# A change to a kernel

A Trainium2 kernel in raw Bass. Each change is traced through the code before it is run; then its result is given, and at the end why.

## The kernel

This version passes the check below. Parts that the changes do not touch are left out, as marked.

~~~python
import numpy as np
from contextlib import ExitStack
import concourse.bass as bass
# ... lines 4 to 9 stand in the diff
BIG = 1.0e30
EPS = 1e-5
T = 8
BE = 128 * T
W = 64
class Sizes:
    def __init__(self, n, e):
        self.n = n
        self.e = e
        self.blocks = -(-e // BE)
        self.blocks += self.blocks % 2
        self.tiles = -(-(n + 1 + W) // 128)
        self.nc = self.tiles * 128
        self.idle = n + 1
        self.smax = W + self.blocks + -(-(n + 1) // W) + 3
        assert self.idle + W <= self.nc and self.smax <= 512
class At:
    def __init__(self, i, c):
        self.i, self.c = i, c
    def __add__(self, d):
        return At(self.i, self.c + d)
    def __sub__(self, d):
        return At(self.i, self.c - d)
    @property
    def slot(self):
        return self.c % 3
    def times(self, k, add):
        return self.i * k + (self.c // 3 * k + add)
    def value(self):
        return self.i * 3 + self.c
def gnn_program(nc, z, a):
    ctx = ExitStack()
    with ctx:
        build(nc, z, a, ctx)
def build(nc, z, a, ctx):
    B, NCOL, NT, SM = z.blocks, z.nc, z.tiles, z.smax
    N = z.n
    def sb(name, shape, dt=F32):
        return ctx.enter_context(nc.sbuf_tensor(name, shape, dt))
    def pb(name, shape, dt=F32):
        return ctx.enter_context(nc.psum_tensor(name, shape, dt))
    def sem(name):
        return ctx.enter_context(nc.semaphore(name))
# ... lines 53 to 59 stand in the diff
    bd16 = sb("bd16", [128, T * 64])
    wkvq = sb("wkvq", [65, 3, 192])
    bd32 = sb("bd32", [128, 3, 256])
    wskip = sb("wskip", [65, 3, 64])
# ... lines 64 to 69 stand in the diff
    bf = sb("bf", [128, SM])
    tbl = sb("tbl", [128, 2, SM], I32)
    ntr = sb("ntr", [128, 1], I32)
    fl = sb("fl", [1, 2, B], I32)
    flf = sb("flf", [1, 2, B])
    wi = sb("wi", [1, 2, B], I32)
    pe_ = sb("pe_", [1, 4, B + 1])
    pcol = sb("pcol", [128, 2, 2])
    cmp_ = sb("cmp_", [128, 2, SM])
    dlh = sb("dlh", [128, 2, 128])
    ones = sb("ones", [128, 128])
# ... lines 81 to 125 stand in the diff
    def op(k, f, *waits):
        count[k] += 1
        def run(e):
            for s, v in waits:
                e.wait_ge(s, v)
            f(e).then_inc(done[k], 1)
        queue[k].append(run)
        return done[k], count[k]
    def dma(k, s, n, f, *waits):
        def run(e):
            for q, v in waits:
                e.wait_ge(q, v)
            f(e).then_inc(s, 16)
        queue[k].append(run)
        return s, n
    def last(k):
        return done[k], count[k]
    s_w = sem("s_w")
    nw = [0]
    def load(out, src, k="S"):
        nw[0] += 16
        dma(k, s_w, nw[0], lambda e, out=out, src=src: e.dma_start(out, src))
# ... lines 148 to 151 left out
    x_t = dma("S", s_x, 16, lambda e: e.dma_start(XR[:, :, :], a["x"].rearrange("(t p) c -> p t c", p=128)))
    dma("A", s_fl, 16, lambda e: e.dma_start(fl[:, 0, :], a["dst_first"]))
    fl_t = dma("A", s_fl, 32, lambda e: e.dma_start(fl[:, 1, :], a["dst_last"]))
    zb = op("V", lambda e: e.memset(bd16[:, :], 0.0))
    zb2 = op("V", lambda e: e.memset(bd32[:, :, :], 0.0))
    queue["S"].append(lambda e: e.wait_ge(*zb2))
    load(w1[0:64, :], a["W1"][0:64, :])
    load(w1[64:65, :], row(a["b1"], 1))
# ... lines 160 to 163 left out
    for l in range(3):
        for m, c in enumerate("kvq"):
            load(wkvq[0:64, l, 64 * m:64 * m + 64], a[f"W{c}{l}"])
            load(wkvq[64:65, l, 64 * m:64 * m + 64], row(a[f"b{c}{l}"], 1))
# ... lines 168 to 170 left out
        load(wskip[64:65, l, :], row(a[f"bs{l}"], 1))
    load(pra[:, :], a["prelu"].rearrange("(a m) -> a m", a=1).to_broadcast([64, 1]))
    w_t = (s_w, nw[0])
    op("G", lambda e: e.memset(ident[:, :], 0.0))
    op("G", lambda e: e.memset(cmat[:, :], 0.0))
    op("G", lambda e: e.memset(e0[:, :], 0.0))
    g0 = op("G", lambda e: e.memset(ones[:, :], 1.0))
    op("G", lambda e: e.affine_select(out=ident[:, :], in_=ident[:, :], compare_op=ALU.not_equal, fill=1.0,
                                      base=0, pattern=[[-1, 128]], channel_multiplier=1), g0)
    op("G", lambda e: e.affine_select(out=cmat[:, :], in_=cmat[:, :], compare_op=ALU.not_equal, fill=1.0,
                                      base=-127, pattern=[[128, W]], channel_multiplier=1))
# ... lines 182 to 188 stand in the diff
    v = op("V", lambda e: e.tensor_scalar(wi[:, 1, :], wi[:, 0, :], 6, None, ALU.arith_shift_right), v)
    v = op("V", lambda e: e.memset(pe_[:, :, :], 0.0), v)
    v = op("V", lambda e: e.memset(pe_[:, 3, :], 1.0), v)
    v = op("V", lambda e: e.tensor_copy(pe_[:, 0, 0:B], wi[:, 1, :]), v)
    v = op("V", lambda e: e.tensor_scalar(pe_[:, 0, 0:B], pe_[:, 0, 0:B], 1.0, None, ALU.add), v)
    v = op("V", lambda e: e.tensor_tensor_scan(pe_[:, 1, 1:B + 1], pe_[:, 3, 0:B], pe_[:, 0, 0:B], 0.0,
                                               ALU.mult, ALU.add), v)
    v = op("V", lambda e: e.scalar_tensor_tensor(pe_[:, 2, 0:B], pe_[:, 1, 0:B], -float(W), flf[:, 0, :],
                                                 ALU.mult, ALU.add), v)
    v = op("V", lambda e: e.tensor_tensor(pe_[:, 0, 0:B - 1], pe_[:, 2, 1:B], pe_[:, 2, 0:B - 1], ALU.subtract), v)
    v = op("V", lambda e: e.memset(pe_[:, 0, B - 1:B], 0.0), v)
    HB = B // 2
    for k in range(2):
        op("P", lambda e, k=k: e.matmul(pQ[0:HB, k:k + 1], pe_[:, 1, 1 + k:B + 1:2], ones[0:1, 0:1],
                                        start=True, stop=True), v, g_t)
        op("P", lambda e, k=k: e.matmul(pQ[0:HB, 2 + k:3 + k], pe_[:, 0, k:B:2], ones[0:1, 0:1],
                                        start=True, stop=True))
    p = op("P", lambda e: e.matmul(pQ[:, 4:5], ones[0:1, :], flf[:, 0, 0:1], start=True, stop=True))
    v = op("V", lambda e: e.tensor_copy(pcol[0:HB, :, :], pQ[0:HB, 0:4].rearrange("p (a b) -> p a b", a=2)), p)
    f0 = sb("f0", [128, 1])
    op("V", lambda e: e.tensor_copy(f0[:, :], pQ[:, 4:5]))
    for k in range(2):
        op("V", lambda e, k=k: e.tensor_scalar(cmp_[0:HB, k, :], iof[0:HB, :], pcol[0:HB, 0, k:k + 1], None,
                                               ALU.is_ge), v)
        v2 = op("V", lambda e, k=k: e.tensor_scalar(dlh[0:HB, k, :], ones[0:HB, :], pcol[0:HB, 1, k:k + 1], None,
                                                    ALU.mult))
    for k in range(2):
        op("P", lambda e, k=k: e.matmul(pS[:, 0:SM], ones[0:HB, :], cmp_[0:HB, k, :],
                                        start=k == 0, stop=k == 1), v2)
    for k in range(2):
        p = op("P", lambda e, k=k: e.matmul(pG[:, 0:SM], dlh[0:HB, k, :], cmp_[0:HB, k, :],
                                            start=k == 0, stop=k == 1))
    idle = float(z.idle)
    v = op("V", lambda e: e.scalar_tensor_tensor(bf[:, :], iof[:, :], float(W), pG[:, 0:SM], ALU.mult, ALU.add), p)
    v = op("V", lambda e: e.tensor_scalar(bf[:, :], bf[:, :], f0[:, 0:1], idle, ALU.add, ALU.min), v)
    v3 = op("V", lambda e: e.tensor_scalar(cmp_[:, 0, :], pS[:, 0:SM], float(B), idle, ALU.is_ge, ALU.mult), v)
# ... lines 225 to 247 stand in the diff
        s = op("A", lambda e: e.activation(st[:, 2, :], st[:, 1, :], ACT.Sqrt), v)
# ... lines 249 to 255 stand in the diff
            for j in range(m):
                w = [v, g_t] if c < 2 else [evs[c - 2]]
                pt = op("P", lambda e, c=c, j=j: e.transpose(bank[c % 2][0:64, 128 * j:128 * j + 128],
                                                             WK[:, 4 * c + j, :], ident[:, :]), *w)
            evs.append(op("A", lambda e, c=c, m=m: e.activation(
                hT[0:64, 512 * c:512 * c + 128 * m], bank[c % 2][0:64, 0:128 * m], ACT.Relu), pt))
# ... lines 262 to 270 stand in the diff
            for j in range(m):
                w = [evs[c // 2]] + ([free[c - 2]] if c >= 2 else [w_t])
                pt = op("P", lambda e, c=c, j=j: e.matmul(
# ... lines 274 to 293 stand in the diff
            n = min(512, NCOL - 512 * c)
            sl = slice(512 * c, 512 * c + n)
            wc = slice(0, n)
            buf = fbuf[:, 0, 0:n]
            buf2 = fbuf[:, 1, 0:n]
# ... lines 299 to 309 stand in the diff
            if kind == "mean":
                v = op("V", lambda e, buf=buf, sl=sl: e.tensor_scalar(hT[0:64, sl], buf, 0.0, None, ALU.max), v)
            elif kind == "mid":
                v = op("V", lambda e, buf=buf, buf2=buf2: e.tensor_scalar(buf2, buf, 0.0, pra[:, 0:1], ALU.min,
                                                                         ALU.mult), v)
                v = op("V", lambda e, buf=buf, buf2=buf2, sl=sl: e.scalar_tensor_tensor(
                    hT[0:64, sl], buf, 0.0, buf2, ALU.max, ALU.add), v)
            else:
                v = op("V", lambda e, buf=buf, sl=sl: e.tensor_copy(hT[0:64, sl], buf), v)
            op("V", lambda e, sl=sl: e.memset(acc[:, sl], 0.0))
            evs.append(v)
        return evs
    def add_rows(evs):
        bank = [pE[0], pE[1]]
        out = []
        for c in range(-(-NT // 8)):
            m = min(8, NT - 8 * c)
            for j in range(m):
                t = 8 * c + j
                w = [evs[t // 4]] + ([out[c - 2]] if c >= 2 else [])
                pt = op("P", lambda e, c=c, j=j, t=t: e.transpose(bank[c % 2][:, 64 * j:64 * j + 64],
                                                                  hT[0:64, 128 * t:128 * t + 128],
                                                                  ident[0:64, 0:64]), *w)
            out.append(op("V", lambda e, c=c, m=m: e.tensor_tensor(
                XR[:, 8 * c:8 * c + m, :], XR[:, 8 * c:8 * c + m, :],
                bank[c % 2][:, 0:64 * m].rearrange("p (t c) -> p t c", t=m), ALU.add), pt))
        return out
    spare = sem("spare")
    def edge_pass(name, kind, l, heads, start, qtab, kvtab, eat, ready):
# ... lines 339 to 360 stand in the diff
        s_g = [sem(f"{name}_g{u}") for u in range(3)]
        stage = {k: {o[2:]: o[0] for o in order[k]} for k in order}
        pos = {k: {o[2:]: n for n, o in enumerate(order[k])} for k in order}
# ... lines 364 to 371 stand in the diff
            e.sem_inc(spare, 1)
        def ge16(e, sems, per, s):
            e.wait_ge(sems[s.slot], s.times(16 * per, 16 * per))
        def v_O(e, s):
            u = s.slot
            ge16(e, s_i, 1, s)
            after(e, "P", "agg7", s - 3)
            return e.scalar_tensor_tensor(
                O[u][:, :, :], sdn[u][:, T:2 * T].unsqueeze(2).to_broadcast([128, T, W]),
                bf[:, bass.ds(s.value(), 1)],
                iof[:, 0:W].unsqueeze(1).to_broadcast([128, T, W]), ALU.subtract, ALU.is_equal)
# ... lines 383 to 389 stand in the diff
            if isinstance(s.i, int) and s.i == 0 and s.c == 0:
                return e.memset(cont[u][:, :], 0.0)
            return e.tensor_scalar(cont[u][:, :], sdn[before][:, 2 * T - 1:2 * T],
                                   bf[:, bass.ds(s.value(), 1)], None, ALU.is_equal)
        def v_kj(e, s):
            u = s.slot
            ge16(e, s_g, T, s)
            after(e, "P", "e1", s)
            after(e, "V", "alpha", s - 1)
            return e.tensor_tensor(kj[:, :, :], G[u][:, :, 0:64],
                                   pE[u][:, :].rearrange("p (j c) -> p j c", c=64), ALU.add)
        def v_vj(e, s):
            u = s.slot
            return e.tensor_tensor(vj[u][:, :, :], G[u][:, :, 64:128],
# ... lines 404 to 410 stand in the diff
            after(e, "V", "prod", s)
            return e.tensor_reduce(al[u][:, 0:H * T].rearrange("p (h j) -> p j h", h=H),
                                   kj[:, :, :].rearrange("p j (h c) -> p j h c", h=H), AX.X, ALU.add)
# ... lines 414 to 469 stand in the diff
            else:
# ... lines 471 to 478 stand in the diff
            if att:
                after(e, "V", "vj", s - 3)
                return e.matmul(pE[u][:, 0:256], ea[u][:, 0:128], bd32[:, l, :], start=True, stop=True)
            after(e, "A", "relu", s - 3)
            return e.matmul(pE[u][:, :], ea[u][:, 0:128], bd16[:, :], start=True, stop=False)
        def p_e1(e, s):
            u = s.slot
            return e.matmul(pE[u][:, 256:512], ea[u][:, 128:256], bd32[:, l, :], start=True, stop=True)
# ... lines 487 to 505 stand in the diff
            hold(e)
            return e.transpose(pAT[0:H * T, :], al[u][:, 0:H * T], ident[:, :])
        def p_Fb(e, s):
            after(e, "V", "scan", s)
            hold(e)
            return e.transpose(pFb[:, 0:H * T], Fs[0:H * T, :], ident[0:H * T, 0:H * T])
        def p_Mn(e, s, j):
# ... lines 513 to 526 stand in the diff
            if j == 0:
                if att:
                    after(e, "V", "vals", s)
                else:
# ... lines 531 to 581 stand in the diff
                    table[k][part](e, s, int(o[2 + len(part):])).then_inc(prog[k], 1)
# ... lines 583 to 589 stand in the diff
                    e.wait_ge(*w)
# ... lines 591 to 612 stand in the diff
                after(e, "A", "tb", s - 3)
                for h in range(2):
                    e.dma_start(dr[u][T * h:T * h + T, :],
                                a["dr"][bass.ds(b, 1)].rearrange("a p c -> (a p) c")).then_inc(s_l[u], 16)
        def sync(e):
            for w in ready:
# ... lines 619 to 626 stand in the diff
            ge16(e, s_i, 1, s)
            hold(e)
            after(e, "V", "vj", s - 3)
            hold(e)
            for j in range(T):
                e.indirect_dma_start(G[u][:, j, :], None, kvtab,
                                     bass.IndirectOffsetOnAxis(ap=sdn[u][:, j:j + 1], axis=0)).then_inc(s_g[u], 16)
        def pool(e):
            for w in ready:
# ... lines 636 to 643 stand in the diff
        queue["S"].append(sync)
# ... lines 645 to 662 stand in the diff
    o1 = dma("S", s_o, 16, lambda e: e.dma_start(
        a["out"][0:128 * full, :].rearrange("(t p) c -> p t c", p=128), XR[:, 0:full, :]), out[-1])
    if N % 128:
        o1 = dma("S", s_o, 32, lambda e: e.dma_start(a["out"][128 * full:N, :], XR[0:N % 128, full, :]))
    queue["S"].append(lambda e: e.wait_ge(*o1))
    block = ctx.enter_context(nc.Block())
    @block.sync
    def _(e):
        for f in queue["S"]:
            f(e)
    @block.gpsimd
    def _(e):
        for f in queue["G"]:
            f(e)
    @block.scalar
    def _(e):
        for f in queue["A"]:
# ... lines 680 to 685 left out
    def _(e):
        for f in queue["P"]:
            f(e)
def layout(x, src, dst, edge_attr_16, edge_attr_32, z):
# ... lines 690 to 695 left out
    s[:z.e] = src
# ... lines 697 to 702 left out
    out["sdn"] = np.ascontiguousarray(np.concatenate([s3, d3, nx], axis=1).transpose(0, 2, 1))
# ... lines 704 to 716 left out
def arrays_of(inputs, z):
    out = layout(*(np.asarray(inputs[k]) for k in ("x", "src", "dst", "edge_attr_16", "edge_attr_32")), z)
# ... lines 719 to 725 left out
def kernel(**inputs):
    import concourse.bacc as bacc
    from concourse.bass_utils import run_bass_kernel_spmd
    z = Sizes(inputs["x"].shape[0], inputs["src"].shape[0])
    arrays = arrays_of(inputs, z)
    nc = bacc.Bacc("TRN2", target_bir_lowering=False, num_devices=1)
    a = {k: nc.dram_tensor(f"in_{k}", v.shape, mybir.dt.from_np(v.dtype), kind="ExternalInput").ap()
         for k, v in arrays.items()}
    a["out"] = nc.dram_tensor("out_0", (z.n, 64), F32, kind="ExternalOutput").ap()
# ... lines 735 to 737 left out
~~~

## The check

Each version is built for the chip and then run in the instruction-level simulator with its race detector on. The run must end, and the outputs must be finite and agree with the reference within bounds. A version can fail by a data race, a semaphore race, a deadlock, NaN or inf, wrong values, a read of memory that it has not written, or a refusal by the build. The simulator fills memory that was never written with NaN and refuses most reads of bytes that still belong to an earlier tile.

## Change 1, to the kernel above

~~~diff
--- before.py
+++ after.py
@@ -4,6 +4,7 @@
 from concourse import mybir
 F32 = mybir.dt.float32
 I32 = mybir.dt.int32
+BF16 = mybir.dt.bfloat16
 ALU = mybir.AluOpType
 ACT = mybir.ActivationFunctionType
 AX = mybir.AxisListType
@@ -53,7 +54,8 @@
     XR = sb("XR", [128, NT, 64])
     WK = sb("WK", [128, NT, 64])
     hT = sb("hT", [65, NCOL])
-    acc = sb("acc", [128, NCOL])
+    acc = sb("acc", [66, NCOL])
+    SQ = sb("SQ", [128, NT, 64])
     st = sb("st", [128, 4, NT])
     w1 = sb("w1", [65, 64])
     wr = sb("wr", [65, 64])
@@ -64,6 +66,9 @@
     pra = sb("pra", [64, 1])
     ident = sb("ident", [128, 128])
     cmat = sb("cmat", [128, W])
+    cmb = sb("cmb", [128, W], BF16)
+    idb = sb("idb", [128, 128], BF16)
+    sel = sb("sel", [66, 2, 64])
     e0 = sb("e0", [64, 1])
     ioi = sb("ioi", [128, SM], I32)
     iof = sb("iof", [128, SM])
@@ -81,45 +86,52 @@
     n3 = sb("n3", [1, 2, SM])
     fbuf = sb("fbuf", [64, 2, 512])
     stg = sb("stg", [128, 2, 4, 192])
+    stq = sb("stq", [128, 2, 4, 192], BF16)
+    rq = sb("rq", [128, 4, 64])
     G = [sb(f"G{u}", [128, T, 128]) for u in range(3)]
     sdn = [sb(f"sdn{u}", [128, 3 * T], I32) for u in range(3)]
     ea = [sb(f"ea{u}", [128, 256]) for u in range(3)]
     dr = [sb(f"dr{u}", [16, 128], I32) for u in range(3)]
-    qw = [sb(f"qw{u}", [W, 64]) for u in range(3)]
+    qw = [sb(f"qw{u}", [W, 192], BF16) for u in range(3)]
     O = [sb(f"O{u}", [128, T, W]) for u in range(3)]
-    OTs = [sb(f"OTs{u}", [W, T, 128]) for u in range(3)]
+    Ob = [sb(f"Ob{u}", [128, T, W], BF16) for u in range(3)]
+    OTs = [sb(f"OTs{u}", [W, T, 128], BF16) for u in range(3)]
     kj = sb("kj", [128, T, 64])
     vj = [sb(f"vj{u}", [128, T, 64]) for u in range(3)]
-    vals = [sb(f"vals{u}", [128, T, 128]) for u in range(3)]
+    vals = [sb(f"vals{u}", [128, T, 66]) for u in range(3)]
     al = [sb(f"al{u}", [128, 2 * T]) for u in range(3)]
     tb = [sb(f"tb{u}", [16, 128]) for u in range(3)]
-    flg = sb("flg", [16, 128])
+    flg = [sb(f"flg{u}", [16, 128]) for u in range(3)]
     Fs = sb("Fs", [16, 128])
-    fw = [sb(f"fw{u}", [128, T, 4]) for u in range(3)]
+    fw = [sb(f"fw{u}", [128, T, 8], BF16) for u in range(3)]
     cont = [sb(f"cont{u}", [128, 1]) for u in range(3)]
-    cr = sb("cr", [128, 4])
+    cr = sb("cr", [128, 8], BF16)
+    fm = sb("fm", [128, T, 2])
     pbm = sb("pbm", [W, T + 1])
     X = sb("X", [W, 2, T + 1])
-    Mm = sb("Mm", [W, 4])
+    Mm = sb("Mm", [W, 2])
+    Mb = sb("Mb", [W, 8], BF16)
+    X1 = sb("X1", [W, 2, T + 1])
+    d1 = sb("d1", [128, T, 2])
     df = sb("df", [W, 2])
-    fb = sb("fb", [W, 128])
+    fb = sb("fb", [W, 66])
     dd = sb("dd", [128, T, 2])
     pE = [pb(f"pE{u}", [128, T * 64]) for u in range(3)]
-    pOT = pb("pOT", [W, T * 128])
+    pOT = pb("pOT", [W, T * 128], BF16)
+    pY = pb("pY", [128, 512])
     pQ = pb("pQ", [128, 512])
-    pY = pOT[:, 0:512]
     pS = pb("pS", [128, 512])
     pG = pb("pG", [128, 512])
     pAT = pS[0:16, 0:128]
     pFb = pS[:, 128:144]
-    pMn = pS[0:W, 160:160 + 4 * (T + 1)]
-    pMe = pS[:, 200:200 + 4 * T]
-    pFac = pG[:, 64:65]
-    def dram(name, shape):
-        return nc.dram_tensor(name, shape, F32, kind="Internal").ap()
-    PT = dram("PT", [NCOL, 64])
+    pMn = pS[0:W, 160:160 + 5 * (T + 1)]
+    pMe = pS[:, 256:256 + 5 * T]
+    pFac = pG[0:66, 64:65]
+    def dram(name, shape, dt=F32):
+        return nc.dram_tensor(name, shape, dt, kind="Internal").ap()
+    PT = dram("PT", [NCOL, 192], BF16)
     KV = [dram(f"KV{l}", [NCOL, 128]) for l in range(3)]
-    QT = [dram(f"QT{l}", [NCOL, 64]) for l in range(3)]
+    QT = [dram(f"QT{l}", [NCOL, 192], BF16) for l in range(3)]
     queue = {k: [] for k in "VAPGS"}
     done = {k: sem(f"done_{k}") for k in "VAPG"}
     count = dict.fromkeys("VAPG", 0)
@@ -182,7 +194,17 @@
     op("G", lambda e: e.affine_select(out=e0[:, :], in_=e0[:, :], compare_op=ALU.not_equal, fill=1.0,
                                       base=0, pattern=[[1, 1]], channel_multiplier=1))
     op("G", lambda e: e.iota(ioi[:, :], pattern=[[1, SM]], base=0, channel_multiplier=0))
+    op("G", lambda e: e.memset(sel[:, :, :], 1.0))
+    gs = last("G")
+    op("G", lambda e: e.affine_select(out=sel[:, 0, :], in_=sel[:, 0, :], compare_op=ALU.is_equal, fill=0.0,
+                                      base=-64, pattern=[[0, 64]], channel_multiplier=1), gs)
+    op("G", lambda e: e.affine_select(out=sel[:, 1, :].rearrange("p (a b) -> p a b", a=2),
+                                      in_=sel[:, 1, :].rearrange("p (a b) -> p a b", a=2),
+                                      compare_op=ALU.is_equal, fill=0.0,
+                                      base=-64, pattern=[[-1, 2], [0, 32]], channel_multiplier=1), gs)
     g_t = last("G")
+    op("V", lambda e: e.tensor_copy(cmb[:, :], cmat[:, :]), g_t)
+    op("V", lambda e: e.tensor_copy(idb[:, :], ident[:, :]), g_t)
     io_t = op("V", lambda e: e.tensor_copy(iof[:, :], ioi[:, :]), g_t)
     op("V", lambda e: e.tensor_copy(flf[:, :, :], fl[:, :, :]), fl_t)
     v = op("V", lambda e: e.tensor_tensor(wi[:, 0, :], fl[:, 1, :], fl[:, 0, :], ALU.subtract))
@@ -225,23 +247,23 @@
     v = op("V", lambda e: e.tensor_tensor(bf[:, :], bf[:, :], cmp_[:, 0, :], ALU.max), v3)
     op("V", lambda e: e.tensor_copy(tbl[:, 1, :], bf[:, :]), v)
     op("V", lambda e: e.tensor_scalar(tbl[:, 0, :], pS[:, 0:SM], float(B - 1), None, ALU.min))
-    v = op("V", lambda e: e.tensor_scalar(n3[:, 0, :], iof[0:1, :], 3.0, 2.0, ALU.mult, ALU.add))
+    v = op("V", lambda e: e.tensor_scalar(n3[:, 0, :], iof[0:1, :], 3.0, 3.0, ALU.mult, ALU.add))
     v = op("V", lambda e: e.tensor_scalar(n3[:, 0, :], n3[:, 0, :], pe_[:, 1, B:B + 1], None, ALU.is_le), v)
     v = op("V", lambda e: e.tensor_reduce(n3[:, 1, 0:1], n3[:, 0, :], AX.X, ALU.add), v)
     t_t = op("V", lambda e: e.tensor_copy(ntr[0:1, :], n3[:, 1, 0:1]), v)
     op("V", lambda e: e.memset(hT[64:65, :], 1.0))
     op("V", lambda e: e.memset(pMe, 0.0))
-    op("V", lambda e: e.memset(flg[:, :], 0.0))
     op("V", lambda e: e.memset(acc[:, :], 0.0))
     for u in range(3):
-        op("V", lambda e, u=u: e.memset(vals[u][:, :, 64:128], 1.0))
+        op("V", lambda e, u=u: e.memset(flg[u][:, :], 0.0))
+        op("V", lambda e, u=u: e.memset(vals[u][:, :, 64:66], 1.0))
     def norm_rows(xt):
         bank = [pQ, pY]
         v = op("V", lambda e: e.tensor_reduce(st[:, 0, :], XR[:, :, :], AX.X, ALU.add), xt)
         v = op("V", lambda e: e.tensor_scalar(st[:, 0, :], st[:, 0, :], 1.0 / 64, None, ALU.mult), v)
         v = op("V", lambda e: e.tensor_tensor(WK[:, :, :], XR[:, :, :], st[:, 0, :].unsqueeze(2).to_broadcast(
             [128, NT, 64]), ALU.subtract), v)
-        sq = acc[:, 0:NT * 64].rearrange("p (t c) -> p t c", c=64)
+        sq = SQ[:, :, :]
         v = op("V", lambda e: e.tensor_tensor(sq, WK[:, :, :], WK[:, :, :], ALU.mult), v)
         v = op("V", lambda e: e.tensor_reduce(st[:, 1, :], sq, AX.X, ALU.add), v)
         v = op("V", lambda e: e.tensor_scalar(st[:, 1, :], st[:, 1, :], 1.0 / 64, EPS, ALU.mult, ALU.add), v)
@@ -249,7 +271,6 @@
         v = op("V", lambda e: e.reciprocal(st[:, 3, :], st[:, 2, :]), s)
         v = op("V", lambda e: e.tensor_tensor(WK[:, :, :], WK[:, :, :], st[:, 3, :].unsqueeze(2).to_broadcast(
             [128, NT, 64]), ALU.mult), v)
-        op("V", lambda e: e.memset(acc[:, 0:NT * 64], 0.0))
         evs = []
         for c in range(-(-NT // 4)):
             m = min(4, NT - 4 * c)
@@ -262,9 +283,10 @@
         return evs
     s_t = [sem(f"s_t{l}") for l in range(2)]
     nt = [0, 0]
-    def tables(evs, lhs_n, weights, outs):
+    def tables(evs, lhs_n, weights, kv, qt):
         bank = [pE[0], pE[1]]
-        free = []
+        free, qs = [], []
+        nt0 = nt[0]
         for c in range(-(-NT // 2)):
             m = min(2, NT - 2 * c)
             g = (c // 2) % 2
@@ -274,20 +296,37 @@
                     bank[c % 2][:, lhs_n * j:lhs_n * j + lhs_n], hT[:, 256 * c + 128 * j:256 * c + 128 * j + 128],
                     weights, start=True, stop=True), *w)
             w = [pt] + ([(s_t[g], nt[g])] if c % 2 == 0 and nt[g] else [])
+            if c % 2 == 0 and len(qs) > 1:
+                w.append(qs[-2])
             ev = op("A", lambda e, c=c, m=m, g=g: e.activation(
                 stg[:, g, 2 * (c % 2):2 * (c % 2) + m, 0:lhs_n],
                 bank[c % 2][:, 0:lhs_n * m].rearrange("p (t c) -> p t c", t=m), ACT.Copy), *w)
             free.append(ev)
             if c % 2 == 1 or 2 * c + m >= NT:
                 t0, tn = 4 * (c // 2), min(4, NT - 4 * (c // 2))
-                for tab, c0, cn in outs:
+                if kv is not None:
                     nt[g] += 16
-                    dma("S", s_t[g], nt[g], lambda e, tab=tab, t0=t0, tn=tn, g=g, c0=c0, cn=cn: e.dma_start(
-                        tab[128 * t0:128 * (t0 + tn), :].rearrange("(t p) c -> p t c", p=128),
-                        stg[:, g, 0:tn, c0:c0 + cn]), ev)
+                    dma("S", s_t[g], nt[g], lambda e, t0=t0, tn=tn, g=g: e.dma_start(
+                        kv[128 * t0:128 * (t0 + tn), :].rearrange("(t p) c -> p t c", p=128),
+                        stg[:, g, 0:tn, 0:128]), ev)
+                src = stg[:, g, 0:tn, lhs_n - 64:lhs_n]
+                hi, mi, lo = (stq[:, g, 0:tn, 64 * k:64 * k + 64] for k in range(3))
+                rr = rq[:, 0:tn, :]
+                w = [ev] + ([(s_t[g], nt[g] - 16 * (kv is not None))] if c > 3 or nt0 else [])
+                v = op("V", lambda e, a=hi, b=src: e.tensor_copy(a, b), *w)
+                v = op("V", lambda e, a=rr, b=src, c_=hi: e.tensor_tensor(a, b, c_, ALU.subtract), v)
+                v = op("V", lambda e, a=mi, b=rr: e.tensor_copy(a, b), v)
+                v = op("V", lambda e, a=lo, b=rr, c_=mi: e.tensor_tensor(a, b, c_, ALU.subtract), v)
+                qs.append(v)
+                nt[g] += 16
+                dma("S", s_t[g], nt[g], lambda e, t0=t0, tn=tn, g=g: e.dma_start(
+                    qt[128 * t0:128 * (t0 + tn), :].rearrange("(t p) c -> p t c", p=128),
+                    stq[:, g, 0:tn, :]), v)
         return [(s_t[0], nt[0]), (s_t[1], nt[1])]
-    def fold(kind, l, vt):
+    def fold(kind, l, rows):
         bank = [pQ, pY]
+        bank2 = [pE[1], pE[2]]
+        vt = op("V", lambda e: e.memset(pbm[:, :], 0.0))
         evs = []
         lhs = wr[:, :] if kind == "mean" else wskip[:, l, :]
         for c in range(-(-NCOL // 512)):
@@ -299,11 +338,15 @@
             w = [w_t, vt] if c < 2 else [evs[c - 2]]
             pt = op("P", lambda e, c=c, sl=sl, n=n: e.matmul(bank[c % 2][0:64, 0:n], lhs, hT[:, sl],
                                                              start=True, stop=True), *w)
+            pd = op("P", lambda e, c=c, sl=sl, n=n: e.matmul(bank2[c % 2][0:64, 0:n], sel[0:rows, rows - 65, :],
+                                                             acc[0:rows, sl], start=True, stop=True))
             v = last("V")
             if kind == "mean":
-                v = op("V", lambda e, sl=sl, buf=buf: e.tensor_scalar(buf, acc[64:128, sl], 1.0, None, ALU.max), vt, v)
+                v = op("V", lambda e, c=c, n=n, buf=buf: e.tensor_scalar(buf, bank2[c % 2][0:64, 0:n], 1.0, None,
+                                                                         ALU.max), vt, v, pd)
             else:
-                v = op("V", lambda e, sl=sl, buf=buf: e.tensor_scalar(buf, acc[64:128, sl], 1e-16, None, ALU.add), vt, v)
+                v = op("V", lambda e, c=c, n=n, buf=buf: e.tensor_scalar(buf, bank2[c % 2][0:64, 0:n], 1e-16, None,
+                                                                         ALU.add), vt, v, pd)
             v = op("V", lambda e, buf=buf: e.reciprocal(buf, buf), v)
             v = op("V", lambda e, buf=buf, sl=sl: e.tensor_tensor(buf, acc[0:64, sl], buf, ALU.mult), v)
             v = op("V", lambda e, buf=buf, c=c, n=n: e.tensor_tensor(buf, buf, bank[c % 2][0:64, 0:n], ALU.add), v, pt)
@@ -339,22 +382,25 @@
         H, C = heads, 64 // heads
         scale = 1.0 / float(np.sqrt(np.float32(C)))
         att = kind == "att"
+        AR = 64 + H
         if att:
             order = {
-                "V": ["B flag", "B scan", "A O", "A last", "A cont", "B fw", "B cr", "A kj", "B pbm", "B X",
-                      "B Mm", "B df", "A vj", "A prod", "B d", "A alpha", "B vals", "B facc", "B acc"],
-                "P": ["B aT", "A e0", "A e1", "B Fb"] + [f"A OT{m}" for m in range(T)]
-                     + [f"B Mn{j}" for j in range(T + 1)] + [f"A q{j}" for j in range(T)]
-                     + [f"B Me{j}" for j in range(T)] + ["B fac"] + [f"B agg{j}" for j in range(T)],
-                "A": ["A tb", "A OTs", "B fb", "B w"],
+                "V": ["B scan", "A O", "C facc", "C acc", "B fm", "B fhi", "B flo", "B cr", "A kj", "B pbm",
+                      "B X1", "B X", "B Mm", "B Mhi", "B Mlo", "B df", "A vj", "B d1", "B d", "A prod",
+                      "A alpha", "B vals", "A last", "A cont", "A flag"],
+                "P": ["B Fb", "A e0", "A e1"] + [f"A OT{m}" for m in range(T)]
+                     + [f"B Mn{j}" for j in range(T + 1)] + [f"A q{j}" for j in range(3 * T)]
+                     + [f"B Me{j}" for j in range(T)] + ["A aT", "B fac"] + [f"B agg{j}" for j in range(T)],
+                "A": ["A tb", "A Ob", "A OTs", "B fb", "B fbw", "B w"],
             }
         else:
             order = {
-                "V": ["A O", "B acc"],
+                "V": ["A O", "C acc"],
                 "P": [f"A OT{m}" for m in range(T)] + [f"B agg{j}" for j in range(T)]
-                     + ["A e0"] + [f"A q{j}" for j in range(T)],
-                "A": ["A OTs", "A relu"],
+                     + ["A e0"] + [f"A q{j}" for j in range(3 * T)],
+                "A": ["A Ob", "A OTs", "A relu"],
             }
+        lead = {"A": 1, "B": 0, "C": -1}
         prog = {k: sem(f"{name}_{k}") for k in "VPA"}
         s_i = [sem(f"{name}_i{u}") for u in range(3)]
         s_l = [sem(f"{name}_l{u}") for u in range(3)]
@@ -364,8 +410,8 @@
         K = {k: len(order[k]) for k in order}
         NL = 4 if att else 2
         def val(k, o, s):
-            t1 = s + 1 if stage[k][o] == "B" else s
-            return (t1 + 3).times(3 * K[k], 0) + (t1.c % 3) * K[k] + pos[k][o] + 1
+            t4 = s + (4 - lead[stage[k][o]])
+            return t4.times(3 * K[k], 0) + (t4.c % 3) * K[k] + pos[k][o] + 1
         def after(e, k, o, s):
             e.wait_ge(prog[k], val(k, o, s))
         def hold(e):
@@ -383,7 +429,7 @@
         def v_last(e, s):
             u = s.slot
             after(e, "P", f"Mn{T}", s - 3)
-            return e.tensor_tensor(fw[u][:, :, H:H + 1], sdn[u][:, T:2 * T].unsqueeze(2),
+            return e.tensor_tensor(fw[u][:, :, 2 * H:2 * H + 1], sdn[u][:, T:2 * T].unsqueeze(2),
                                    sdn[u][:, 2 * T:3 * T].unsqueeze(2), ALU.not_equal)
         def v_cont(e, s):
             u, before = s.slot, (s - 1).slot
@@ -404,7 +450,7 @@
                                    pE[u][:, :].rearrange("p (j c) -> p j c", c=64), ALU.add)
         def v_prod(e, s):
             after(e, "V", "kj", s)
-            after(e, "P", "q7", s)
+            after(e, "P", "q23", s)
             return e.tensor_tensor(kj[:, :, :], kj[:, :, :], pQ[:, :].rearrange("p (j c) -> p j c", c=64), ALU.mult)
         def v_alpha(e, s):
             u = s.slot
@@ -414,56 +460,79 @@
         def v_flag(e, s):
             u = s.slot
             after(e, "A", "tb", s)
-            after(e, "V", "scan", s - 1)
-            return e.tensor_tensor(flg[0:H * T, 1:128], tb[u][0:H * T, 0:127], tb[u][0:H * T, 1:128], ALU.subtract)
+            return e.tensor_tensor(flg[u][0:H * T, 1:128], tb[u][0:H * T, 0:127], tb[u][0:H * T, 1:128],
+                                   ALU.subtract)
         def v_scan(e, s):
+            u = s.slot
             after(e, "V", "flag", s)
             after(e, "P", "aT", s)
-            return e.tensor_tensor_scan(Fs[0:H * T, :], flg[0:H * T, :], pAT[0:H * T, :], -BIG, ALU.add, ALU.max)
-        def v_fw(e, s):
+            return e.tensor_tensor_scan(Fs[0:H * T, :], flg[u][0:H * T, :], pAT[0:H * T, :], -BIG, ALU.add, ALU.max)
+        def v_fm(e, s):
             u = s.slot
             after(e, "P", "Fb", s)
             after(e, "V", "last", s)
-            return e.tensor_tensor(fw[u][:, :, 0:H], pFb[:, 0:H * T].rearrange("p (h j) -> p j h", h=H),
-                                   fw[u][:, :, H:H + 1].to_broadcast([128, T, H]), ALU.mult)
+            return e.tensor_tensor(fm[:, :, 0:H], pFb[:, 0:H * T].rearrange("p (h j) -> p j h", h=H),
+                                   fw[u][:, :, 2 * H:2 * H + 1].to_broadcast([128, T, H]), ALU.mult)
+        def v_fhi(e, s):
+            after(e, "V", "fm", s)
+            return e.tensor_copy(fw[s.slot][:, :, 0:H], fm[:, :, 0:H])
+        def v_flo(e, s):
+            u = s.slot
+            after(e, "V", "fhi", s)
+            return e.tensor_tensor(fw[u][:, :, H:2 * H], fm[:, :, 0:H], fw[u][:, :, 0:H], ALU.subtract)
+        NM = 2 * H + 1
+        pmn = pMn[:, 0:(T + 1) * NM].rearrange("p (j h) -> p j h", h=NM)
+        pme = pMe[:, 0:T * NM].rearrange("p (j h) -> p j h", h=NM)
         def v_cr(e, s):
             u = s.slot
             after(e, "V", "cont", s)
-            return e.tensor_scalar(cr[:, 0:H + 1], pMe[:, (T - 1) * (H + 1):T * (H + 1)], cont[u][:, 0:1], None,
-                                   ALU.mult)
-        pmn = pMn[:, 0:(T + 1) * (H + 1)].rearrange("p (j h) -> p j h", h=H + 1)
-        pme = pMe[:, 0:T * (H + 1)].rearrange("p (j h) -> p j h", h=H + 1)
+            return e.tensor_scalar(cr[:, 0:NM], pme[:, T - 1, :], cont[u][:, 0:1], None, ALU.mult)
         def v_pbm(e, s):
             after(e, "P", f"Mn{T}", s)
-            after(e, "V", "X", s - 1)
-            return e.tensor_scalar(pbm[:, :], pmn[:, :, H], -1.0, BIG, ALU.add, ALU.mult)
+            return e.tensor_scalar(pbm[:, :], pmn[:, :, 2 * H], -1.0, BIG, ALU.add, ALU.mult)
+        def v_X1(e, s):
+            after(e, "V", "pbm", s)
+            return e.tensor_tensor(X1[:, 0:H, :], pmn[:, :, 0:H].rearrange("p j h -> p h j"),
+                                   pbm[:, :].unsqueeze(1).to_broadcast([W, H, T + 1]), ALU.add)
         def v_X(e, s):
-            after(e, "V", "pbm", s)
-            return e.tensor_tensor(X[:, 0:H, :], pmn[:, :, 0:H].rearrange("p j h -> p h j"),
-                                   pbm[:, :].unsqueeze(1).to_broadcast([W, H, T + 1]), ALU.add)
+            after(e, "V", "X1", s)
+            return e.tensor_tensor(X[:, 0:H, :], pmn[:, :, H:2 * H].rearrange("p j h -> p h j"),
+                                   X1[:, 0:H, :], ALU.add)
         def v_Mm(e, s):
             after(e, "V", "X", s)
             return e.tensor_reduce(Mm[:, 0:H], X[:, 0:H, :], AX.X, ALU.max)
+        def v_Mhi(e, s):
+            after(e, "V", "Mm", s)
+            return e.tensor_copy(Mb[:, 0:H], Mm[:, 0:H])
+        def v_Mlo(e, s):
+            after(e, "V", "Mhi", s)
+            return e.tensor_tensor(Mb[:, H:2 * H], Mm[:, 0:H], Mb[:, 0:H], ALU.subtract)
         def v_df(e, s):
-            after(e, "V", "Mm", s)
+            after(e, "A", "fbw", s - 1)
             return e.tensor_tensor(df[:, 0:H], X[:, 0:H, T], Mm[:, 0:H], ALU.subtract)
+        def v_d1(e, s):
+            u = s.slot
+            after(e, "P", f"Me{T - 1}", s)
+            return e.tensor_tensor(d1[:, :, 0:H], al[u][:, 0:H * T].rearrange("p (h j) -> p j h", h=H),
+                                   pme[:, :, 0:H], ALU.subtract)
         def v_d(e, s):
-            u = s.slot
-            after(e, "P", "Me7", s)
-            return e.tensor_tensor(dd[:, :, 0:H], al[u][:, 0:H * T].rearrange("p (h j) -> p j h", h=H),
-                                   pme[:, :, 0:H], ALU.subtract)
+            after(e, "V", "d1", s)
+            return e.tensor_tensor(dd[:, :, 0:H], d1[:, :, 0:H], pme[:, :, H:2 * H], ALU.subtract)
         def v_vals(e, s):
             u = s.slot
             after(e, "A", "w", s)
             after(e, "V", "vj", s)
-            return e.tensor_tensor(vals[u][:, :, 0:64], vj[u][:, :, :], vals[u][:, :, 64:128], ALU.mult)
+            return e.tensor_tensor(
+                vals[u][:, :, 0:64].rearrange("p j (h c) -> p j h c", h=H),
+                vj[u][:, :, :].rearrange("p j (h c) -> p j h c", h=H),
+                vals[u][:, :, 64:64 + H].unsqueeze(3).to_broadcast([128, T, H, C]), ALU.mult)
         base_of = {}
         def v_facc(e, s):
             base_of[s.c] = e.value_load(tbl[0:1, 1, bass.ds(s.value(), 1)], min_val=0, max_val=z.idle)
             after(e, "P", "agg7", s)
             after(e, "V", "acc", s - 1)
-            c = acc[:, bass.ds(base_of[s.c], 1)]
-            return e.tensor_scalar(c, c, pFac, None, ALU.mult)
+            c = acc[0:AR, bass.ds(base_of[s.c], 1)]
+            return e.tensor_scalar(c, c, pFac[0:AR, :], None, ALU.mult)
         def v_acc(e, s):
             if att:
                 after(e, "V", "facc", s)
@@ -471,8 +540,8 @@
                 base_of[s.c] = e.value_load(tbl[0:1, 1, bass.ds(s.value(), 1)], min_val=0, max_val=z.idle)
                 after(e, "V", "acc", s - 1)
             after(e, "P", "agg7", s)
-            c = acc[:, bass.ds(base_of[s.c], W)]
-            return e.tensor_tensor(c, c, pG[:, 0:64], ALU.add)
+            c = acc[0:AR, bass.ds(base_of[s.c], W)]
+            return e.tensor_tensor(c, c, pG[0:AR, 0:64], ALU.add)
         def p_e0(e, s):
             u = s.slot
             ge16(e, s_l, NL, s)
@@ -487,19 +556,18 @@
         def p_OT(e, s, m):
             u = s.slot
             if m == 0:
-                after(e, "V", "O", s)
-                after(e, "A", "OTs", s - 1)
+                after(e, "A", "Ob", s)
                 hold(e)
-            return e.transpose(pOT[:, 128 * m:128 * m + 128], O[u][:, m, :], ident[:, :])
-        def p_q(e, s, j):
-            u = s.slot
-            if j == 0:
+            return e.transpose(pOT[:, 128 * m:128 * m + 128], Ob[u][:, m, :], idb[:, :])
+        def p_q(e, s, n):
+            u = s.slot
+            j, k = n // 3, n % 3
+            if n == 0:
                 after(e, "A", "OTs", s)
-                if att:
-                    after(e, "V", "prod", s - 1)
+                hold(e)
             out = pQ if att else pE[u]
-            return e.matmul(out[:, 64 * j:64 * j + 64], OTs[u][:, j, :], qw[u][:, :],
-                            start=att, stop=att or j == T - 1)
+            return e.matmul(out[:, 64 * j:64 * j + 64], OTs[u][:, j, :], qw[u][:, 64 * k:64 * k + 64],
+                            start=att and k == 0, stop=k == 2 if att else n == 3 * T - 1)
         def p_aT(e, s):
             u = s.slot
             after(e, "V", "alpha", s)
@@ -513,14 +581,16 @@
             u = s.slot
             if j == 0:
                 after(e, "V", "cr", s)
-            lhs = cmat[:, :] if j == T else O[u][:, j, :]
-            rhs = cr[:, 0:H + 1] if j == T else fw[u][:, j, 0:H + 1]
+                hold(e)
+            lhs = cmb[:, :] if j == T else Ob[u][:, j, :]
+            rhs = cr[:, 0:NM] if j == T else fw[u][:, j, 0:NM]
             return e.matmul(pmn[:, j, :], lhs, rhs, start=True, stop=True)
         def p_Me(e, s, j):
             u = s.slot
             if j == 0:
-                after(e, "V", "Mm", s)
-            return e.matmul(pme[:, j, :], OTs[u][:, j, :], Mm[:, 0:H + 1],
+                after(e, "V", "Mlo", s)
+                hold(e)
+            return e.matmul(pme[:, j, :], OTs[u][:, j, :], Mb[:, 0:NM],
                             start=True, stop=True)
         def p_agg(e, s, j):
             u = s.slot
@@ -531,51 +601,57 @@
                     after(e, "A", "relu", s)
                 if not att:
                     after(e, "V", "acc", s - 1)
-            return e.matmul(pG[:, 0:64], vals[u][:, j, :], O[u][:, j, :], start=j == 0, stop=j == T - 1)
+            return e.matmul(pG[0:AR, 0:64], vals[u][:, j, 0:AR], O[u][:, j, :], start=j == 0, stop=j == T - 1)
         def p_fac(e, s):
-            after(e, "A", "fb", s)
+            after(e, "A", "fbw", s)
             after(e, "V", "acc", s - 1)
-            return e.matmul(pFac, fb[:, :], e0[:, :], start=True, stop=True)
+            return e.matmul(pFac[0:AR, :], fb[:, 0:AR], e0[:, :], start=True, stop=True)
         def a_tb(e, s):
             u = s.slot
             ge16(e, s_l, NL, s)
             after(e, "V", "flag", s - 3)
             return e.activation(tb[u][0:H * T, :], dr[u][0:H * T, :], ACT.Identity, scale=BIG)
+        def a_Ob(e, s):
+            u = s.slot
+            after(e, "V", "O", s)
+            after(e, "P", f"Mn{T}" if att else "OT7", s - 3)
+            return e.activation(Ob[u][:, :, :], O[u][:, :, :], ACT.Copy)
         def a_OTs(e, s):
             u = s.slot
             after(e, "P", "OT7", s)
-            after(e, "P", "Me7" if att else "q7", s - 3)
+            after(e, "P", "Me7" if att else "q23", s - 3)
             return e.activation(OTs[u][:, :, :], pOT[:, :].rearrange("p (a b) -> p a b", a=T), ACT.Copy)
         def a_fb(e, s):
             after(e, "V", "df", s)
             after(e, "P", "fac", s - 1)
             return e.activation(
-                fb[:, :].rearrange("p (a h c) -> p a h c", a=2, h=H),
-                df[:, 0:H].unsqueeze(1).unsqueeze(3).to_broadcast([64, 2, H, C]), ACT.Exp, scale=scale)
+                fb[:, 0:64].rearrange("p (h c) -> p h c", h=H),
+                df[:, 0:H].unsqueeze(2).to_broadcast([W, H, C]), ACT.Exp, scale=scale)
+        def a_fbw(e, s):
+            return e.activation(fb[:, 64:64 + H], df[:, 0:H], ACT.Exp, scale=scale)
         def a_w(e, s):
             u = s.slot
             after(e, "V", "d", s)
             after(e, "P", "agg7", s - 3)
-            return e.activation(vals[u][:, :, 64:128].rearrange("p j (h c) -> p j h c", h=H),
-                                dd[:, :, 0:H].unsqueeze(3).to_broadcast([128, T, H, C]), ACT.Exp, scale=scale)
+            return e.activation(vals[u][:, :, 64:64 + H], dd[:, :, 0:H], ACT.Exp, scale=scale)
         def a_relu(e, s):
             u = s.slot
-            after(e, "P", "q7", s)
+            after(e, "P", "q23", s)
             after(e, "P", "agg7", s - 3)
             return e.activation(vals[u][:, :, 0:64], pE[u][:, :].rearrange("p (j c) -> p j c", c=64), ACT.Relu)
-        table = {"V": dict(O=v_O, last=v_last, cont=v_cont, kj=v_kj, vj=v_vj, prod=v_prod, alpha=v_alpha,
-                           flag=v_flag, scan=v_scan, fw=v_fw, cr=v_cr, pbm=v_pbm, X=v_X, Mm=v_Mm, df=v_df,
+        table = {"V": dict(fm=v_fm, fhi=v_fhi, flo=v_flo, X1=v_X1, Mhi=v_Mhi, Mlo=v_Mlo, d1=v_d1, O=v_O, last=v_last, cont=v_cont, kj=v_kj, vj=v_vj, prod=v_prod, alpha=v_alpha,
+                           flag=v_flag, scan=v_scan, cr=v_cr, pbm=v_pbm, X=v_X, Mm=v_Mm, df=v_df,
                            d=v_d, vals=v_vals, facc=v_facc, acc=v_acc),
                  "P": dict(e0=p_e0, e1=p_e1, OT=p_OT, q=p_q, aT=p_aT, Fb=p_Fb, Mn=p_Mn, Me=p_Me, agg=p_agg,
                            fac=p_fac),
-                 "A": dict(tb=a_tb, OTs=a_OTs, fb=a_fb, w=a_w, relu=a_relu)}
+                 "A": dict(tb=a_tb, OTs=a_OTs, Ob=a_Ob, fb=a_fb, fbw=a_fbw, w=a_w, relu=a_relu)}
         def emit(e, k, t, stages):
             for n, o in enumerate(order[k]):
                 if o[0] not in stages:
                     e.wait_ge(prog[k], (t + 4).times(3 * K[k], 0) + (t + 4).c % 3 * K[k] + n)
                     e.sem_inc(prog[k], 1)
                     continue
-                s = t if o[0] == "B" else t + 1
+                s = t + lead[o[0]]
                 f = table[k].get(o[2:])
                 if f is None:
                     part = o[2:].rstrip("0123456789")
@@ -583,7 +659,7 @@
                 else:
                     f(e, s).then_inc(prog[k], 1)
         def count_of(e):
-            return e.value_load(ntr[0:1, 0:1], min_val=1, max_val=(SM - 1) // 3)
+            return e.value_load(ntr[0:1, 0:1], min_val=1, max_val=(SM - 2) // 3)
         def engine(k):
             def run(e):
                 for w in start[k]:
@@ -591,22 +667,24 @@
                 e.sem_inc(prog[k], 3 * K[k])
                 n = count_of(e)
                 emit(e, k, At(0, -1), "A")
+                emit(e, k, At(0, 0), "AB")
                 with e.Fori(0, n) as i:
-                    for c in range(3):
-                        emit(e, k, At(i, c), "AB")
-                emit(e, k, At(n, 0), "B")
+                    for c in (1, 2, 3):
+                        emit(e, k, At(i, c), "ABC")
+                emit(e, k, At(n, 1), "BC")
+                emit(e, k, At(n, 2), "C")
                 e.wait_ge(prog[k], val_end(k, n))
                 hold(e)
             return run
         def val_end(k, n):
-            return n * (3 * K[k]) + 5 * K[k]
+            return n * (3 * K[k]) + 7 * K[k]
         def loads(e, s):
             u = s.slot
             b = e.value_load(tbl[0:1, 0, bass.ds(s.value(), 1)], min_val=0, max_val=B - 1)
             base = e.value_load(tbl[0:1, 1, bass.ds(s.value(), 1)], min_val=0, max_val=z.idle)
             after(e, "V", "cont" if att else "O", s - 2 if att else s - 3)
             e.dma_start(sdn[u][:, :], a["sdn"][bass.ds(b, 1)].rearrange("a p c -> (a p) c")).then_inc(s_i[u], 16)
-            after(e, "P", "q7", s - 3)
+            after(e, "P", "q23", s - 3)
             e.dma_start(ea[u][:, 0:eat.shape[2]], eat[bass.ds(b, 1)].rearrange("a p c -> (a p) c")).then_inc(s_l[u], 16)
             e.dma_start(qw[u][:, :], qtab[bass.ds(base, W), :]).then_inc(s_l[u], 16)
             if att:
@@ -619,8 +697,9 @@
                 e.wait_ge(*w)
             n = count_of(e)
             loads(e, At(0, 0))
+            loads(e, At(0, 1))
             with e.Fori(0, n) as i:
-                for c in (1, 2, 3):
+                for c in (2, 3, 4):
                     loads(e, At(i, c))
         def gathers(e, s):
             u = s.slot
@@ -636,8 +715,9 @@
                 e.wait_ge(*w)
             n = count_of(e)
             gathers(e, At(0, 0))
+            gathers(e, At(0, 1))
             with e.Fori(0, n) as i:
-                for c in (1, 2, 3):
+                for c in (2, 3, 4):
                     gathers(e, At(i, c))
         for k in "VPA":
             queue[k].append(engine(k))
@@ -645,18 +725,18 @@
         if att:
             queue["G"].append(pool)
     evs = norm_rows(x_t)
-    ready = tables(evs, 64, w1[:, :], [(PT, 0, 64)])
+    ready = tables(evs, 64, w1[:, :], None, PT)
     vt = last("V")
     edge_pass("m", "mean", 0, 1, {"V": [t_t], "P": [w_t, vt], "A": [t_t]}, PT, None, a["ea16"], ready + [t_t])
-    evs = fold("mean", 0, last("V"))
+    evs = fold("mean", 0, 65)
     out = add_rows(evs)
     evs = norm_rows(out[-1])
     for l in range(3):
-        ready = tables(evs, 192, wkvq[:, l, :], [(KV[l], 0, 128), (QT[l], 128, 64)])
-        vt = op("V", lambda e: e.memset(Mm[:, :], 1.0))
+        ready = tables(evs, 192, wkvq[:, l, :], KV[l], QT[l])
+        vt = op("V", lambda e: e.memset(Mb[:, :], 1.0))
         edge_pass(f"a{l}", "att", l, 2 if l < 2 else 1, {"V": [], "P": [vt], "A": [vt]},
                   QT[l], KV[l], a["ea32"], ready + [t_t])
-        evs = fold("mid" if l < 2 else "last", l, last("V"))
+        evs = fold("mid" if l < 2 else "last", l, 66 if l < 2 else 65)
     out = add_rows(evs)
     s_o = sem("s_o")
     full = N // 128
~~~

### Trace

1. The diff, in order.
- Adds `BF16`, shrinks `acc` to 66 rows, and adds `SQ`, `cmb`, `idb`, `sel`, `stq`, `rq`, `Ob`, `fm`, `X1`, `d1` and `Mb`.
- `flg` becomes three buffers. `qw`, `OTs`, `fw`, `cr`, `PT` and `QT` become bf16.
- PSUM: `pOT` becomes bf16, `pY` becomes its own tensor, and the `pS` and `pG` slices change.
- Setup: `sel` selects, casts `cmb`/`idb`, `n3` offset 3.0. `norm_rows` uses `SQ` and drops an `acc` memset.
- `tables`: a three-way bf16 split on V, with extra waits on `s_t` and `qs`.
- `fold`: a second matmul `pd` into `bank2 = [pE[1], pE[2]]`, which V reads.
- `edge_pass`: stages A, B and C, new orders, hi/lo operations, new trip counts, a load lead of two.
- The calls pass `kv`, `qt`, `rows` and the `Mb` memset.

2. PSUM total. Three `pE` tensors take 512 fp32 each, one bank apiece. `pOT` is 1024 bf16, which is 2048 bytes. `pY`, `pQ`, `pS` and `pG` take one each. The sum is eight banks, exactly the size. In `pS`: `pAT` 0 to 127, `pFb` 128 to 143, `pMn` 160 to 204, `pMe` 256 to 295, with no overlap. The `pOT` transposes are bf16 in and out with runs of 128, so each pair is an aligned word.

3. Is `sel` right? The first select keeps 1.0 where p - 64 is 0, so row 64 alone. The second keeps row 64 for columns 0 to 31 and row 65 for 32 to 63. With `rows - 65` the plane is 0 or 1, matching `AR = 64 + H`. The Pool writes precede `g_t`, V waits `g_t` for `cmb`, and P in `fold` waits on a later V count. Closed.

4. Progress values. `lead` is 1, 0 and -1, so `t4 = s + 3`, `s + 4` or `s + 5`. A skipped slot waits on `(t+4)` times K plus n and increments once. Block t = -1 starts at 3K, matching `sem_inc(prog[k], 3 * K[k])`. The blocks run -1, 0, 1 to 3n, 3n+1 and 3n+2: 3n+4 in all, ending at 3n·K + 7K. That equals `val_end`. Loads run s = 0, 1, then 2 to 3n+1, and the last A stage is t = 3n, s = 3n+1. They agree.

5. Is bank `pS` shared safely? P writes Fb after scan. V reads it in fm, then cr reads `pMe`; Mn0 waits for cr. pbm waits Mn8, X1 and X read, and Me0 waits for Mlo, which follows X. d1 and d read after Me7. `A aT` waits alpha, and alpha stands after d in V's order. Scan then waits aT. The bank passes back and forth under waits.

6. The removed prod wait before q. P's Mn0 in block t waits for cr(t), which V runs after prod(t), issued in block t-1. q(t+1) comes after Mn in P's order, so `pQ` has been read. In the mean pass q goes to `pE[u]`, freed by relu(s-3), which e0 waits for. Both cases are ordered.

7. df lost its direct wait on Mm. Mhi waited Mm, Mlo waited Mhi, and Mm waited X; df follows those waits on V. Its own wait covers A's fbw(s-1), so `df` is not overwritten early.

8. `fold` on its own. Take K = ceil(NCOL/512) chunks. At chunk c, P waits evs[c-2] and issues two matmuls, the second `matmul(bank2[c % 2][0:64, 0:n], sel...)`. V reads `bank2[c % 2]` with `pd` waited for. Chunks 0, 2, 4 land in `pE[1]`; chunks 1, 3, 5 in `pE[2]`. Within `fold`, reuse after two chunks is closed by evs[c-2].

9. What happens to `pE[1]` after `fold`? The old `fold` wrote only pQ and pY. In the layer loop the next user for l = 0 and 1 is `tables(evs, 192, ...)`, with `bank = [pE[0], pE[1]]`. Its wait is `w = [evs[c // 2]] + ([free[c - 2]] if c >= 2 else [w_t])`. At c = 1 that is evs[0] and w_t, and the matmul writes `pE[1]`. Who waits for V's read of the last even fold chunk?

10. Run K = 3. P issues pd(0) into `pE[1]`, pd(1) into `pE[2]`, waits evs[0], then issues pd(2) into `pE[1]`. V has finished chunk 0 only, and still owes all of chunk 1 before it reads `pE[1]` for chunk 2. P enters `tables`: c = 0 writes `pE[0]` after evs[0]; c = 1 waits evs[0] and w_t, both already met, and writes `pE[1]`. No wait names evs[2]. The next V-related wait, evs[1], comes at c = 2. So a TensorE write and a VectorE read of `pE[1]` are unordered, and the pd(2) denominators can be replaced.

11. Does a larger K close it? P leaves `fold` having waited only evs[K-3]. Of chunks K-2 and K-1 one is even, uses `pE[1]`, and is unread. evs[0] never covers it for K of 3 or more. For K of 1 or 2 the even chunk is 0 and evs[0] does cover it. The size is not printed; K is 3 from nine tiles, n of 960 or more. The buffers and `smax` bound of 512 suggest a graph above that.

12. The other follower. `add_rows` writes `pE[1]` at its c = 1, t = 8, after evs[2]. With K = 3 that covers chunk 2. With K of 5 or more the even chunk is 4 or later, and t = 8 waits only evs[2], already passed. `out[c - 2]` applies only from c = 2. This reaches the same gap after the mean fold, before the layers begin.

13. The `tables` split: `stq` reuse waits for the previous DMA count on `s_t[g]`, less the kv increment just scheduled, and `stg` reuse adds `qs[-2]`. That is sufficient.

14. Weighing. The Trainium skill, on PSUM, says two engines on one bank and quadrant at once is a collision, and asks for semaphore guards by bank. Here the same bytes are also rewritten before being read. The missing order is structural for any K of 3 or more. Lost denominators would also spoil values, but the race detector should meet the unordered pair first. The forecast is a data race on `pE[1]` between V's denominator read in `fold` and P's next writes.

Verdict before the run: it fails with a data race (chance of passing: 9 in 100).

### Result

The version failed with a data race.

~~~text
PsumBankConflict: PSUM bank conflict (core 0): DVE READ(pE1) and the earlier PE WRITE(pE1) both use PSUM bank 1, partitions 0-31, and nothing orders them: the earlier instruction is PE instruction #8474 and engine DVE is only synchronized with PE instructions through #8458.
Prior Instruction I-8147 :  PE Matmult wait:S[done_V]>=125 out=[dt.float32@pE1_set+448:[[512, 128], [1, 64]]] in=[dt.float32@ident_set:[[128, 64], [1, 64]], dt.float32@hT_set+1920:[[6400, 64], [1, 128]]] start_tensor_calc=True stop_tensor_calc=True is_transpose=True tile_size=(64, 128) tile_position=(0, 0)  update:S[done_P]++1
Current Instruction I-3687 : DVE TensorScalarPtr wait:S[done_P]>=135 out=[dt.float32@fbuf_set:[[1024, 64], [1, 256]]] in=[dt.float32@pE1_set:[[512, 64], [1, 256]], 1] op0=AluOpType.max reverse0=False op1=AluOpType.bypass reverse1=False apply_transpose=False is_tensor_scalar_addr=False is_scalar_tensor_tensor=False is_tensor_tensor_scan=False negate_second_output=False  update:S[done_V]++1
~~~

## Trying a fix

Step 12 found this. hT's pitch 6400 gives 13 chunks; the 256-column `max` read of pE1 is mean-fold chunk 12, and I-8147, at +448 and hT+1920, is `add_rows` t = 15. P needs the last fold event, which also closes step 10's `tables` path.

~~~diff
--- before.py
+++ after.py
@@ -362,4 +362,5 @@
             op("V", lambda e, sl=sl: e.memset(acc[:, sl], 0.0))
             evs.append(v)
+        queue["P"].append(lambda e: e.wait_ge(*evs[-1]))
         return evs
     def add_rows(evs):
~~~

P now leaves every `fold` only after V's last chunk, so both `bank2` banks have been read before `add_rows` or `tables` writes `pE[1]`. V's last chunk depends only on matmuls already queued ahead of this wait, so no cycle forms, and no memory or count changes. The attention passes run after the mean fold, so this failure says nothing of them; an error in their hi/lo operations or bank order remains the main risk. Chance of passing: 80 in 100.

The patched version passed the check.

The message shows that the order was missing, and the pass shows that a wait behind V's last fold chunk is enough for the check; the patched version was not run on a chip. The patch cures the fault. It gives up an overlap: the first eight `add_rows` transposes and the c = 0 `tables` matmuls, which write only `pE[0]`, now wait for the whole fold too. The `tables` path has the same wait, but no run tested that path alone.

## Why change 1 failed

The Trainium skill's PSUM page supplies the rule: two engines must be semaphore-guarded per bank and quadrant. The earlier kernel read denominators from `acc` in SBUF, so `fold` never touched `pE`, and waits on early fold events were enough for its successors.

The fault could also show on a chip (not run). The page describes collision errors and wrong reads, and transposes from t = 8 could also overwrite the denominators first.

The trace in hindsight. Steps 8 to 12 decided it. Step 12 named the reported site, `add_rows` at c = 1; the message shows a later transpose of that group, under `evs[3]` instead of `evs[2]`. Step 11 left the size open and guessed a large graph; 6400 columns settle it. Steps 9 and 10 put a second site in `tables` after the mid folds. It has the same gap by the code, no run reported it, and the patched version closes it with the wait at the end of `fold`. The simulator's pass of the patched version is consistent with steps 2 to 7 and 13, without settling the chip.

To carry over. When a routine starts using a PSUM bank that its successors also use from another engine, compare its last access to that bank, read or write, with the first waits of each successor; a wait on an early chunk's event does not cover a later chunk's access.
